# A change to a kernel

A Trainium2 kernel in raw Bass. Each change is traced through the code before it is run; then its result is given, and at the end why.

## The inputs

From the reference program:

~~~python
kernel_name = 'mk_gnn_resnorm_d1_gnn_r16_6e1e0a'
~~~

The reference program's inputs, by name, type and shape:

~~~text
x: float32 [3125, 128]
src: int32 [103125]
dst: int32 [103125]
L0_gnn_Wq1: float32 [128, 512]
L0_gnn_bq1: float32 [512]
L0_gnn_Wk1: float32 [128, 512]
L0_gnn_bk1: float32 [512]
L0_gnn_Wv1: float32 [128, 512]
L0_gnn_bv1: float32 [512]
L0_gnn_Ws1: float32 [128, 512]
L0_gnn_bs1: float32 [512]
L0_gnn_Wq2: float32 [512, 256]
L0_gnn_bq2: float32 [256]
L0_gnn_Wk2: float32 [512, 256]
L0_gnn_bk2: float32 [256]
L0_gnn_Wv2: float32 [512, 256]
L0_gnn_bv2: float32 [256]
L0_gnn_Ws2: float32 [512, 128]
L0_gnn_bs2: float32 [128]
~~~

## The kernel

This version passes the check below. Parts that the changes do not touch are left out, as marked.

~~~python
import math
from contextlib import ExitStack
import concourse.bass as bass
import concourse.mybir as mybir
F32 = mybir.dt.float32
F16 = mybir.dt.float16
BF16 = mybir.dt.bfloat16
I32 = mybir.dt.int32
ALU = mybir.AluOpType
ACT = mybir.ActivationFunctionType
AX = mybir.AxisListType
N = 3125
TP = 125
NT = N // TP
C = 128
H1, H2 = 4, 2
# ... lines 17 to 20 left out
CP = NCH // CG
PT = 4
PW = PT * TP
PIECES = [(a, min(a + PW, N)) for a in range(0, N, PW)]
NP = len(PIECES)
JW = 4 * C
JPIECES = [(a, min(a + JW, N)) for a in range(0, N, JW)]
FB = 16
CUTS = ((0, 512), (512, 1024), (1024, 1536), (1536, 2048), (2048, 2432), (2432, 2816), (2816, N))
# ... lines 30 to 33 left out
LEAD = 5
# ... lines 35 to 40 stand in the diff
STORES_AT = {(14, 0): ((0, 6),), (14, 1): ((6, 12),), (24, 1): ((12, 18),), (NT, 0): ((18, 23), (23, NT))}
NORMS_AT = {(13, h, k): (6 * h + k - 1,) for h in range(2) for k in range(1, 7)}
NORMS_AT.update({(24, h, k): tuple(range(12 + 6 * h + k - 1, min(23, 12 + 6 * h + k))) for h in range(2) for k in range(1, 7)})
ROW_SPLIT = ((0, 112), (112, TP))
WD = 6
CB = 160
CA = -(-N // CB)
ROWS = WD * CA
WB = 6
KW = 2
PAIR = 2
BIG = 1.5 * 2.0 ** 23
NBAT = -(-N // (WD * WB))
# ... lines 54 to 56 left out
PER_BANK = 512 // CB
# ... lines 58 to 64 stand in the diff
LOGS = 4
UNIT_BANKS = 3
SOON = 4
LOG_SPLIT = ((0, 112), (112, ROWS))
SLOW = 3
MID = 1600.0
FAR = 300.0
STEEP = 2.0 ** 100
NO_COUNT = 2.0 ** -60
SCALE = float(C) ** -0.5
TINY = 1e-30
NO_EDGE = 1e28
P_UP = 2.0 ** 14
LOG_P_UP = math.log(P_UP)
V_UP = 2.0 ** 12
EXPONENT = 0x7F800000
INVERSE = 254 << 23
# ... lines 82 to 84 left out
def wait(eng, sem, value):
    if not (isinstance(value, int) and value <= 0):
        eng.wait_ge(sem, value)
# ... lines 88 to 91 left out
def build(nc, x, src, dst, Wq1, bq1, Wk1, bk1, Wv1, bv1, Ws1, bs1,
          Wq2, bq2, Wk2, bk2, Wv2, bv2, Ws2, bs2, out):
    mask_dram = nc.dram_tensor("mask_scratch", (NBAT * WB * WD, CA * CB), F32, kind="Internal").ap()
    hT_dram = nc.dram_tensor("hT_scratch", (C, H1, N), F32, kind="Internal").ap()
    with ExitStack() as ctx:
        def sb(name, shape, dt=F32):
            return ctx.enter_context(nc.sbuf_tensor(name, shape, dt))
        ident = sb("ident", [C, C])
        s_seen = ctx.enter_context(nc.semaphore("wait_seen"))
        room = sb("room", [C, H1 * N])
        spare = sb("spare", [C, 3 * H1 * H2 * C])
        hT = room[:, :].rearrange("c (k n) -> c k n", k=H1)
        second = {
            "W": [spare[:, i * H1 * H2 * C:(i + 1) * H1 * H2 * C].rearrange("c (k n) -> c k n", k=H1) for i in range(3)],
            "rows": sb("scale_rows2", [C, 3, H2 * C]),
            "v_back": sb("v_back2", [C, H2 * C]),
            "cols": sb("bias_cols2", [C, 2, H2]),
            "h_top": sb("h_top", [C, H1]),
            "s_w": ctx.enter_context(nc.semaphore("w2_loaded")),
            "s_rows": ctx.enter_context(nc.semaphore("bias2_rows_loaded")),
            "s_cols": ctx.enter_context(nc.semaphore("bias2_columns_loaded")),
            "s_h": [ctx.enter_context(nc.semaphore(f"h_loaded{p}")) for p in range(len(H_PIECES))],
        }
        with ExitStack() as lay:
            def sb1(name, shape, dt=F32):
                return lay.enter_context(nc.sbuf_tensor(name, shape, dt))
            layer1 = {
# ... lines 119 to 123 left out
                "Wq": sb1("Wq1_sb", [C, 1, H1 * C]),
                "Ws": sb1("Ws1_sb", [C, 1, H1 * C]),
# ... lines 126 to 134 stand in the diff
            layer2 = {
                "featT": hT,
                "KT": sb2("KT2", [C, H2, 2, N], F16),
                "V": sb2("V2", [C, NT, H2, 2, C], F16),
                "v_back": second["v_back"],
                "Wq": second["W"][1],
# ... lines 141 to 147 stand in the diff
            stats = sb2("stats", [TP, NT, 6])
            projections2(nc, x, bs2, xres, bv2, Ws2, layer2, second, ident, mask, mask_dram, s_first2, s_cleared2)
            attention(nc, 2, H2, H1, layer2, mask_dram, ident, s_seen, xres=xres, y=xres, stats=stats, out=out,
                      mask=mask, s_cleared=s_cleared2)
class Scales:
    def __init__(self, nc, sb, sem, layer, H, KC, W, v_row, bias_cols, v_back, abs_w, abs_rows, top_b, up, bank, ident):
        self.nc, self.H, self.KC, self.W = nc, H, KC, W
        self.v_row, self.cols = v_row, bias_cols
        self.v_back, self.abs_w, self.bank, self.ident = v_back, abs_w, bank, ident
        self.top = sb(f"feature_max{layer}", [C, KC])
        self.top_b = top_b
# ... lines 159 to 190 left out
    def power(self, dve, link, to, of):
        link(dve.tensor_scalar(to.bitcast(I32), of.bitcast(I32), EXPONENT, None, ALU.bitwise_and))
    def inverse(self, dve, link, to, of, sem=None):
        link(dve.tensor_scalar(to.bitcast(I32), of.bitcast(I32), -1, INVERSE, ALU.mult, ALU.add), sem)
# ... lines 195 to 221 left out
    def scale_columns(self, dve, link):
        H = self.H
# ... lines 224 to 231 left out
        eng.wait_ge(self.s_scaled, 4)
# ... lines 233 to 239 stand in the diff
            return ctx.enter_context(nc.sbuf_tensor(name, shape, dt))
        def sem(name):
            return ctx.enter_context(nc.semaphore(name))
# ... lines 243 to 246 left out
        k_room = L["room"]
        xres = k_room[0:TP, 0:NT * C].rearrange("p (t c) -> p t c", c=C)
# ... lines 249 to 256 stand in the diff
        row_iota, col_iota = sb("row_iota", [C, ROWS], F16), sb("col_iota", [C, CB], F16)
        log = sb("log", [ROWS, LOGS, WB * CB])
# ... lines 259 to 265 left out
        last_i, last = sb("last_i", [CP, CG], I32), sb("last", [CP, CG])
# ... lines 267 to 269 left out
        chunk_i, start_i = sb("chunk_i", [C, WG], I32), sb("start_i", [C, WG], I32)
# ... lines 271 to 276 stand in the diff
        digit = late(16, 3, F32)[:, 0:WG * SLOTS]
# ... lines 278 to 295 left out
        bank = [banks[:, i, :] for i in range(8)]
# ... lines 297 to 307 left out
        s_in, s_inp, s_many = sem("inside_ready"), sem("inside_in_psum"), sem("many_ready")
        s_hot, s_cnt, s_log = sem("hot_ready"), sem("count_in_psum"), sem("logarithm_ready")
        s_stored = [sem(f"mask_stored{i}") for i in range(LOGS)]
        s_pad = sem("value_pad_cleared")
        s_part, s_parts = sem("bias_part_chain"), sem("bias_parts_ready")
        s_up, s_hi = sem("unit_in_psum"), sem("unit_hi_ready")
        s_lowp, s_lo = sem("unit_low_in_psum"), sem("unit_low_ready")
# ... lines 315 to 320 stand in the diff
        scales = Scales(nc, sb, sem, 1, H1, 1, (Wk_sb, L["Wq"], Wv_sb), bv_sb,
# ... lines 322 to 326 left out
        EB, LIST_BANK, COUNT_BANK = (5, 6), 4, 7
        LOG_STORED = 16 * len(LOG_SPLIT)
# ... lines 329 to 336 left out
        def psum_values(kind, n):
            return (list_psum(kind, n).rearrange("e (k w) -> e w k", k=KW)
# ... lines 339 to 344 stand in the diff
        def col_hot(b, n):
# ... lines 346 to 349 left out
        def window_counts(u, j, rows=C):
# ... lines 351 to 367 left out
        with nc.Block() as block:
            @block.sync
            def _(sp):
# ... lines 371 to 383 left out
                with nc.allow_non_contiguous_dma("small bias columns"):
                    sp.dma_start(bk_sb[:, :], bk.rearrange("(h c) -> c h", c=C)).then_inc(s_bias, 16)
                    sp.dma_start(L["bq"][:, :], bq.rearrange("(h c) -> c h", c=C)).then_inc(s_bias, 16)
                sp.dma_start(L["bs"][:, :], bs.partition_broadcast(TP)).then_inc(s_late, 16)
# ... lines 388 to 393 stand in the diff
                            sp.dma_start(second["W"][i], W2[i].rearrange("(k c) n -> c k n", c=C)).then_inc(second["s_w"], 16)
                        for i in range(3):
                            sp.dma_start(second["rows"][:, i, :], b2[i].partition_broadcast(C)).then_inc(second["s_rows"], 16)
# ... lines 397 to 411 left out
            def _(act):
# ... lines 413 to 420 left out
                def unit(m, part):
                    psum, *to = unit_parts(m)
                    act.wait_ge((s_up, s_lowp)[part], m + 1)
                    kind, t = order[m]
# ... lines 425 to 438 stand in the diff
                    ins.then_inc((s_hi, s_lo)[part], 1)
# ... lines 440 to 451 left out
                for b in range(NBAT):
                    if b in LISTS_AT:
                        column_values(LISTS_AT.index(b) + 1)
                    if b == ROOT_AT:
# ... lines 456 to 461 stand in the diff
                    if low_of(b) is not None:
                        unit(low_of(b), 1)
                act.wait_ge(s_many, 1)
                is_many = act.value_load(many[0:1, 0:1], min_val=0, max_val=1)
                with act.If(is_many > 0):
# ... lines 467 to 471 left out
                    def general_store(b, u):
# ... lines 473 to 476 left out
                        for r0, r1 in LOG_SPLIT:
                            act.dma_start(stores[bass.ds(b, 1), r0:r1, :, :].rearrange("n p w b -> (n p) w b"),
                                          log[r0:r1, u, :].rearrange("p (w b) -> p w b", b=CB)).then_inc(s_gstored, 16)
                        act.wait_ge(s_gstored, b * LOG_STORED + LOG_STORED)
                    general_store(0, 0)
# ... lines 482 to 487 stand in the diff
                          allow_small_or_imprecise_dtypes=True).then_inc(s_const, 1)
# ... lines 489 to 549 left out
            def _(dve):
                chain = [0]
                def link(ins, sem=None):
                    chain[0] += sem is None
                    ins.then_inc(sem or s_dve, 1)
                    dve.wait_ge(sem or s_dve, chain[0] if sem is None else 1)
# ... lines 556 to 616 left out
                for b in range(NBAT):
# ... lines 618 to 636 left out
                    if b == HIDDEN_AT:
# ... lines 638 to 640 left out
                        dve.wait_ge(s_h_row, 1)
                        dve.tensor_tensor(h_row, h_row, abs_rows[0:1, 2, :], ALU.add).then_inc(s_h_row, 1)
# ... lines 643 to 648 stand in the diff
                        link(dve.scalar_tensor_tensor(valid, row_v, 0.0, valid, ALU.is_ge, ALU.mult))
                        dve.tensor_reduce(inside[:, :], valid, AX.X, ALU.add).then_inc(s_in, 1)
# ... lines 651 to 654 left out
                def ends_on_partitions(which):
                    for n, (of, g0, g1) in enumerate(e_groups):
                        if of == which:
                            dve.wait_ge(s_ep, n + 1)
# ... lines 659 to 664 stand in the diff
# ... lines 665 to 684 left out
                    with dve.Fori(0, NBAT) as b:
                        general_hots(b, 0, 0)
                        with dve.Fori(0, NCH // SLOW // 2) as c:
                            for u in range(2):
# ... lines 689 to 694 stand in the diff
# ... lines 695 to 745 left out
                for b in range(NBAT):
# ... lines 747 to 763 left out
                    if b == HIDDEN_AT + 1:
# ... lines 765 to 767 left out
                        for k in range(H1):
# ... lines 769 to 774 stand in the diff
# ... lines 775 to 823 left out
def projections2(nc, x, bs2, xres, bv, Ws, L, second, ident, mask, mask_dram, s_first, s_cleared):
    hT, KT, V = L["featT"], L["KT"], L["V"]
    with ExitStack() as ctx:
        def sb(name, shape, dt=F32):
            return ctx.enter_context(nc.sbuf_tensor(name, shape, dt))
        def sem(name):
            return ctx.enter_context(nc.semaphore(name))
        Wk_sb, _, Wv_sb = second["W"]
        up, cols, s_h = second["rows"], second["cols"], second["s_h"]
        bk_sb = cols[:, 0, :]
        bv_sb = sb("bv2_sb", [C, H2 * C])
        k_now, v_now = sb("k_now2", [C, 2, JW]), sb("v_now2", [C, 2, H2, C])
        bank = [ctx.enter_context(nc.psum_tensor(f"proj_bank{i}", [C, 512], F32)) for i in range(5)]
# ... lines 837 to 844 left out
        with nc.Block() as block:
            @block.sync
            def _(sp):
                sp.dma_start(bv_sb[:, :], bv.partition_broadcast(C)).then_inc(s_bv, 16)
                for r0, r1 in ROW_SPLIT:
                    sp.dma_start(xres[r0:r1, :, :], x.rearrange("(t p) c -> p t c", p=TP)[r0:r1, :, :]).then_inc(s_x, 16)
# ... lines 851 to 857 stand in the diff
# ... lines 858 to 878 left out
            def _(dve):
                chain = [0]
                def link(ins, sem=None):
                    chain[0] += sem is None
                    ins.then_inc(sem or s_dve, 1)
                    dve.wait_ge(sem or s_dve, chain[0] if sem is None else 1)
# ... lines 885 to 897 left out
                for p, (a, b) in enumerate(JPIECES):
# ... lines 899 to 903 left out
                    for t in blocks_in((a, b)):
# ... lines 905 to 911 left out
                        if t >= CLEAR_FROM and t - CLEAR_FROM < NP:
# ... lines 913 to 919 stand in the diff
# ... lines 920 to 944 left out
def attention(nc, layer, H, KC, L, mask_dram, ident, s_seen, done=(), hT_dram=None, hT=None, second=None, xres=None, y=None, stats=None, out=None,
              mask=None, s_cleared=None):
    v_back2 = second and second["v_back"]
    featT, KT, V, v_back, Wq, Ws, bq = (L[n] for n in ("featT", "KT", "V", "v_back", "Wq", "Ws", "bq"))
    W = H * C if layer == 1 else C
    with ExitStack() as ctx:
        def sb(name, shape, dt=F32):
            return ctx.enter_context(nc.sbuf_tensor(f"{name}_l{layer}", shape, dt))
        def bank(name):
            return ctx.enter_context(nc.psum_tensor(f"{name}_l{layer}", [C, 512], F32))
        def sem(name):
            return ctx.enter_context(nc.semaphore(f"{name}_l{layer}"))
# ... lines 957 to 970 stand in the diff
        piece_max = sb("piece_max", [TP, 2, NP])
# ... lines 972 to 977 left out
        S = [bank(f"score{i}") for i in range(3)]
# ... lines 979 to 986 stand in the diff
# ... lines 987 to 993 left out
# ... lines 994 to 1013 stand in the diff
# ... lines 1014 to 1024 left out
        def score_bank(h, p):
            return S[(p + h % 2) % 3]
# ... lines 1027 to 1038 left out
        with nc.Block() as block:
            @block.sync
            def _(sp):
# ... lines 1042 to 1048 stand in the diff
                    sp.dma_start(hT_dram[:, :, bass.ds(t * TP, TP)], rowsT[:, :].rearrange("c (h n) -> c h n", h=H)
                                 ).then_inc(s_stored, 16)
# ... lines 1051 to 1067 left out
                def tile(t, i, parity):
                    for h in range(H):
# ... lines 1070 to 1081 left out
                        if layer == 1 and h == 0 and not is_first(t):
# ... lines 1083 to 1095 stand in the diff
                    sp.wait_ge(s_score, NP * NT * H)
                    sp.wait_ge(s_stored, 16 * (NT - 1))
# ... lines 1098 to 1104 left out
            def _(pool):
                def query_parts(n, u):
                    pool.wait_ge(s_qs, n + 1).then_inc(s_seen, 1)
                    pool.tensor_copy(QT[:, u, 0, 0:TP], q_now[:, u, :]).then_inc(s_qh, 1)
                    pool.wait_ge(s_qh, n + 1)
                    pool.tensor_tensor(QT[:, u, 1, 0:TP], q_now[:, u, :], QT[:, u, 0, 0:TP], ALU.subtract).then_inc(s_q, 1)
# ... lines 1111 to 1119 left out
                def finish(t, h):
# ... lines 1121 to 1134 left out
                    else:
                        pool.wait_ge(s_out, s)
                        pool.tensor_tensor(y[:, bass.ds(t, 1), :].rearrange("p a c -> p (a c)"), o, rows[:, :],
# ... lines 1138 to 1148 stand in the diff
                            finish(t, h - 1)
                        elif not is_first(t):
                            finish(t - 1, H - 1)
                        if exists(ahead(t, h, 3)[0]):
                            query_parts(s + 3, (h + 3) % 2)
# ... lines 1154 to 1161 stand in the diff
                over_tiles(tile)
                finish(NT - 1, H - 1)
            @block.scalar
            def _(act):
# ... lines 1166 to 1220 left out
                act.mul(bq_s[:, :], bq[:, :], SCALE).then_inc(s_bq, 1)
# ... lines 1222 to 1233 stand in the diff
                    if c < len(HALVES):
# ... lines 1235 to 1240 left out
            @block.vector
# ... lines 1242 to 1253 stand in the diff
                    if h == 0:
                        dve.wait_ge(s_cleared, NP * (s // H) + p + 1)
                    if p == 0:
                        wait(dve, s_max, s - 1)
# ... lines 1258 to 1264 stand in the diff
                        dve.wait_ge(s_masked, NP * (s + 1))
                        dve.tensor_reduce(neg_top[:, :], piece_max[:, h % 2, :], AX.X, ALU.max, negate=True).then_inc(s_top1, 1)
                        dve.wait_ge(s_top1, s + 1)
                        wait(dve, s_w2, s - 1)
                        dve.tensor_scalar(neg_max[:, h % 2:h % 2 + 1], neg_top[:, :], LOG_P_UP, None, ALU.add).then_inc(s_max, 1)
# ... lines 1270 to 1290 left out
                def value_sum(s, h):
                    dve.wait_ge(s_fv, ND * (s + 1))
                    wait(dve, s_out, s - 1)
# ... lines 1294 to 1327 stand in the diff
                        dve.bn_stats(stats[:, t, :], y[:, t, :]).then_inc(s_stats, 1)
# ... lines 1329 to 1340 left out
                def tile(t, i, parity):
                    for h in range(H):
                        s = t * H + h
                        for k in range(NP):
# ... lines 1345 to 1352 left out
                            if (h, k) in CLEAR_AT:
                                piece = CLEAR_AT[h, k]
# ... lines 1355 to 1360 stand in the diff
                                for n, (a, b) in enumerate(NORM_GROUPS[:-1]):
# ... lines 1362 to 1365 left out
                            if k == 0 and h == 1:
                                dve.wait_ge(s_sp, t + 1)
                                wait(dve, s_out, t * H)
                                if layer == 1:
# ... lines 1370 to 1393 stand in the diff
                over_tiles(tile)
# ... lines 1395 to 1402 left out
            def _(pe):
# ... lines 1404 to 1409 left out
                def scores(s, h, p):
# ... lines 1411 to 1415 left out
                    for n, (i, j) in enumerate(products):
                        last = pe.matmul(score_bank(h, p)[:, 0:b - a], QT[:, h % 2, i, :], KT[:, h, j, a:b],
# ... lines 1418 to 1430 stand in the diff
                    for h in range(H):
                        last = pe.transpose(B_skip[:, h * TP:(h + 1) * TP], rows[:, h * C:(h + 1) * C], ident[0:TP, 0:TP])
                    last.then_inc(s_rp, 1)
                def transposes(s, h, q):
                    wait(pe, s_t, NQ * s + q - 1)
                    pe.wait_ge(s_exp, EP * (s + 1))
                    for i, b in enumerate(blocks_in(CUTS[ND + q])):
                        w = width_of(b)
# ... lines 1439 to 1451 stand in the diff
                    return pe.matmul(O[:, 0:C], lo, V[:, b, h, 0, :], start=False, stop=stop, skip_group_check=True)
# ... lines 1453 to 1468 left out
                def tile(t, i, parity):
                    for h in range(H):
                        s = t * H + h
                        for k in range(NP):
# ... lines 1473 to 1487 left out
                            if layer == 1 and k == 4 and h == 0 and not is_first(t):
# ... lines 1489 to 1506 stand in the diff
                    rows_transposed(NT - 1)
_INS = ["x", "src", "dst"] + ["L0_gnn_" + a + b + n for n in "12" for a, b in
                              (("W", "q"), ("b", "q"), ("W", "k"), ("b", "k"), ("W", "v"), ("b", "v"), ("W", "s"), ("b", "s"))]
def kernel(**inputs):
# ... lines 1511 to 1516 left out
    for name in _INS:
        a = _np.ascontiguousarray(inputs[name])
        arrays[f"in_{name}"] = a
        args.append(nc.dram_tensor(f"in_{name}", a.shape, _mybir.dt.from_np(a.dtype), kind="ExternalInput").ap())
# ... lines 1521 to 1524 left out
~~~

## The check

Each version is built for the chip and then run in the instruction-level simulator with its race detector on. The run must end, and the outputs must be finite and agree with the reference within bounds. A version can fail by a data race, a semaphore race, a deadlock, NaN or inf, wrong values, a read of memory that it has not written, or a refusal by the build. The simulator fills memory that was never written with NaN and refuses most reads of bytes that still belong to an earlier tile. The race detector takes semaphore waits and drains, with what follows from them, as order. Queue order serves between TensorE's matmuls and transposes, except in the row-tile case below; on another engine it does not order a compute instruction's write after an earlier compute instruction's read, whatever the distance. It also counts as data races, when nothing orders them, two engines on one PSUM bank and 32-partition quadrant, reads included; two matmuls from different row tiles of one tiling mode into one bank and quadrant; and two Pool instructions in which different Q7 cores both read or both write the same 16 partitions, the cores being counted from each operand's start partition. A wait on an engine's compute instruction covers its earlier compute instructions. Most reads of SBUF or PSUM bytes last written under another tensor's name are refused, padding included.

## Change 1, to the kernel above

~~~diff
--- before.py
+++ after.py
@@ -35,6 +35,7 @@
 H_LATE = (NT - 1) * TP
 H_PIECES = [(a, min(b, H_LATE)) for a, b in JPIECES if a < H_LATE]
 ROOT_BIAS = 127 << 22
+STEPS2 = 12
 FIRST = ((0, CUTS[1][1]), (CUTS[1][1], N))
 XRES_FROM, XRES_PER, CLEAR_FROM = 10, 2, 17
 NORM_GROUPS = ((0, 12), (12, 23), (23, NT))
@@ -58,7 +59,7 @@
 BANKS_PER = WB // PER_BANK
 PAIRS = 2
 LARGEST_AFTER, BOUNDS_AT, SCALE_AFTER, ROOT_AT, KV_FROM, CHECK_AFTER = 1, 2, 5, 6, 13, 31
-HIDDEN_AT, SECOND_AT = 13, 30
+HIDDEN_AT, SECOND_AT, ABS2_AT, BOUNDS2_AT, ROW_AT = 13, 26, 34, (37, 40, 43), 20
 SLOTS_AFTER, LISTS_AT = (11, 17, 23, 29), (13, 19, 25, 31)
 KEPT_BLOCKS = 10
 HOTS = 3
@@ -126,9 +127,14 @@
                 "bq": sb1("bq1_sb", [C, H1]),
                 "bs": sb1("bs1_sb", [TP, H1 * C]),
             }
+            mask = [sb1("mask_even", [TP, N])]
+            s_cleared1 = ctx.enter_context(nc.semaphore("mask1_first_cleared"))
             done = mask_and_projections(nc, x, src, dst, Wk1, bk1, Wv1, bv1, Wq1, bq1, Ws1, bs1,
-                                        ident, layer1, mask_dram, spare, second, (Wk2, Wq2, Wv2), (bk2, bq2, bv2))
-            attention(nc, 1, H1, 1, layer1, mask_dram, ident, s_seen, done, hT_dram=hT_dram, hT=hT, second=second)
+                                        ident, layer1, mask_dram, spare, second, (Wk2, Wq2, Wv2), (bk2, bq2, bv2),
+                                        mask[0], s_cleared1)
+            mask.append(sb1("mask_odd", [TP, N]))
+            attention(nc, 1, H1, 1, layer1, mask_dram, ident, s_seen, done, hT_dram=hT_dram, hT=hT, second=second,
+                      mask=mask, s_cleared=s_cleared1)
         with ExitStack() as lay:
             def sb2(name, shape, dt=F32):
                 return lay.enter_context(nc.sbuf_tensor(name, shape, dt))
@@ -141,7 +147,7 @@
                 "Ws": sb2("Ws2_sb", [C, H1, C]),
                 "bq": second["cols"][:, 1, :],
             }
-            mask = sb2("mask2", [TP, 2, N])
+            mask = [sb2("mask_even2", [TP, N]), sb2("mask_odd2", [TP, N])]
             s_first2 = [ctx.enter_context(nc.semaphore(f"mask2_first{n}")) for n in range(2)]
             s_cleared2 = ctx.enter_context(nc.semaphore("mask2_first_cleared"))
             xres = sb2("xres", [TP, NT, C])
@@ -233,7 +239,7 @@
     def wait_scaled(self, eng):
         eng.wait_ge(self.s_scaled, 6)
 def mask_and_projections(nc, x, src, dst, Wk, bk, Wv, bv, Wq, bq, Ws, bs,
-                         ident, L, mask_dram, spare, second, W2, b2):
+                         ident, L, mask_dram, spare, second, W2, b2, first_mask, s_cleared):
     xT, KT, V = L["featT"], L["KT"], L["V"]
     with ExitStack() as ctx:
         def sb(name, shape, dt=F32):
@@ -249,8 +255,9 @@
         up_at = (H1 - 1) * N
         up = k_room[:, up_at:up_at + 3 * H1 * C].rearrange("c (i n) -> c i n", i=3)
         top_b = k_room[:, 2 * N + 4 * H1 * C:2 * N + 4 * H1 * C + C].rearrange("c (k m) -> c k m", k=1)
-        bv_sb, abs_ws = (k_room[:, 2 * N + i * H1 * C:2 * N + (i + 1) * H1 * C] for i in range(2))
-        abs_bs, h_row = (k_room[0:1, 2 * N + i * H1 * C:2 * N + (i + 1) * H1 * C] for i in range(2, 4))
+        abs2 = k_room[:, 2 * N:2 * N + 3 * H1 * H2 * C].rearrange("c (i k n) -> c i k n", i=3, k=H1)
+        top2_at = up_at + 5 * H1 * C
+        top2 = k_room[:, top2_at:top2_at + H1 * C].rearrange("c (k m) -> c k m", k=H1)
         minus = sb("minus_ident", [C, C], F16)
         hot = sb("hot", [C, HOTS, PAIR * WB * KW * (ROWS + CB)], BF16)
         rel = sb("rel", [C, 2, NWP * KW, 2], F16)
@@ -271,6 +278,8 @@
         inside, many = sb("inside", [C, 1]), sb("many", [1, 1], I32)
         def late(t0, n, dt):
             return V[:, t0:t0 + n, :, :, :].rearrange("p t h a c -> p (t h a c)").bitcast(dt)
+        bv_sb, abs_ws, top_b = late(6, 1, F32), late(2, 1, F32), late(3, 1, F32)[:, 0:C].rearrange("c (k m) -> c k m", k=1)
+        abs_bs, h_row = (late(t, 1, F32)[0:1, :] for t in (4, 5))
         below = V[0:CP, 0:7, :, :, :].rearrange("p t h a c -> p (t h a c)").bitcast(BF16)[:, 0:CG * NWP
                                                                    ].rearrange("p (g w) -> p g w", g=CG)
         got = [late(KEPT_BLOCKS, 3, I32)[:, 0:WG * SLOTS], late(13, 3, I32)[:, 0:WG * SLOTS]]
@@ -315,6 +324,9 @@
         s_rows = sem("bias_rows_loaded")
         s_abs_skip, s_skip_bound = sem("skip_weights_abs_ready"), sem("skip_bound_in_psum")
         s_h_row, s_h_colp, s_h_top = sem("hidden_bound_row_ready"), sem("hidden_bound_in_psum"), sem("hidden_bound_ready")
+        s_top2, s_abs2, s_bound2, s_rows2 = (sem(n) for n in (
+            "hidden_bound_spread", "abs_weights2_ready", "bounds2_summed", "bound_rows2_ready"))
+        s_row, s_again, s_recleared = sem("first_mask_row_loaded"), sem("first_mask_row_reloaded"), sem("first_mask_row_recleared")
         s_ends, s_ends_list, s_ep, s_e = (sem(n) for n in ("edge_lists_loaded", "edge_lists_converted", "ends_in_psum", "ends_ready"))
         s_ghot, s_gfree, s_gcnt, s_glog, s_gstored = (sem(n) for n in (
             "general_hot_ready", "general_hot_free", "general_count_in_psum", "general_log_free", "general_mask_stored"))
@@ -339,6 +351,8 @@
                     .unsqueeze(3).broadcast_to([C, C, KW, 2]))
         def chunks_psum(n):
             return bank[COUNT_BANK if n == 0 else LIST_BANK]
+        def bound2():
+            return bank[LIST_BANK][:, 0:H2 * C]
         def row_hot(b, n):
             at = (b % PAIR * WB * KW + n) * ROWS
             return hot[:, b // PAIR % HOTS, at:at + C]
@@ -388,6 +402,11 @@
                 sp.dma_start(L["Ws"][:, 0, :], Ws).then_inc(s_late, 16)
                 blocks = mask_dram.rearrange("(w j) (a b) -> (j a) w b", j=WD, b=CB)
                 for b in range(NBAT):
+                    if b == ROW_AT:
+                        for i in range(-(-TP // (WB * WD))):
+                            sp.wait_ge(s_stored[i], LOG_STORED)
+                        for r0, r1 in ROW_SPLIT:
+                            sp.dma_start(first_mask[r0:r1, :], mask_dram[r0:r1, 0:N]).then_inc(s_row, 16)
                     if b == SECOND_AT:
                         sp.wait_ge(s_h_row, 2)
                         for i in range(3):
@@ -425,14 +444,16 @@
                     if kind == "V" and part == 0:
                         if t < KEPT_BLOCKS:
                             act.wait_ge(s_start, 2)
+                            act.wait_ge(s_parts, 6)
+                            act.wait_ge(s_h_row, 2)
+                            act.wait_ge(s_h_colp, 1)
                         else:
                             act.wait_ge(s_pad, 1)
                     if kind == "K":
                         h = t // NP
                         if h >= H1 - 2:
                             act.wait_ge(s_parts, 6)
-                            act.wait_ge(s_h_row, 2)
-                            act.wait_ge(s_h_colp, 1)
+                            act.wait_ge(s_bound2, 3)
                         ins = act.activation(to[part], psum, ACT.Identity, bias=bk_sb[:, h:h + 1])
                     else:
                         ins = act.copy(to[part], psum)
@@ -456,6 +477,12 @@
                         scales.root(act)
                     if b == KV_FROM:
                         scales.wait_scaled(act)
+                    if ABS2_AT <= b < ABS2_AT + 3:
+                        i = b - ABS2_AT
+                        act.wait_ge(second["s_w"], 48)
+                        act.wait_ge(second["s_rows"], 48)
+                        act.activation(abs2[:, i, :, :], second["W"][i], ACT.Abs).then_inc(s_abs2, 1)
+                        act.activation(second["rows"][:, i, :], second["rows"][:, i, :], ACT.Abs).then_inc(s_abs2, 1)
                     logarithm(b)
                     if b in unit_of:
                         unit(unit_of[b], 0)
@@ -482,6 +509,10 @@
                     with act.Fori(0, NBAT // PAIRS) as i:
                         for u in range(PAIRS):
                             general_store(PAIRS * i + (u + 1), (u + 1) % PAIRS)
+                    act.wait_ge(s_cleared, NP)
+                    for r0, r1 in ROW_SPLIT:
+                        act.dma_start(first_mask[r0:r1, :], mask_dram[r0:r1, 0:N]).then_inc(s_again, 16)
+                    act.wait_ge(s_again, 16 * len(ROW_SPLIT))
             @block.gpsimd
             def _(pool):
                 pool.iota(first_dst, [[WD, NWP]], base=-int(MID), channel_multiplier=0,
@@ -643,6 +674,16 @@
                     if b == HIDDEN_AT + 5:
                         dve.wait_ge(s_h_colp, 1)
                         dve.tensor_copy(second["h_top"][:, :], bank[LIST_BANK][:, 0:H1]).then_inc(s_h_top, 1)
+                    if b == HIDDEN_AT + 6:
+                        dve.wait_ge(s_h_top, 1)
+                        dve.wait_ge(s_parts, 6)
+                        dve.tensor_copy(top2, second["h_top"][:, :].unsqueeze(2).broadcast_to([C, H1, C])).then_inc(s_top2, 1)
+                    if b - 6 in BOUNDS2_AT:
+                        i = BOUNDS2_AT.index(b - 6)
+                        rows2 = second["rows"][:, i, :]
+                        dve.wait_ge(s_abs2, 6)
+                        dve.wait_ge(s_bound2, i + 1)
+                        dve.scalar_tensor_tensor(rows2, bound2(), TINY, rows2, ALU.max, ALU.add).then_inc(s_rows2, 1)
                     if b == CHECK_AFTER:
                         dve.wait_ge(s_list, 2 * WG)
                         link(dve.tensor_scalar(valid, row_v, float(ROWS), None, ALU.is_lt))
@@ -659,6 +700,12 @@
                             to = (row_of, col_of)[which].rearrange("e (p g) -> e g p", g=CG)[:, g0:g1, :]
                             dve.tensor_copy(to, bank[EB[n % 2]][0:CE, 0:(g1 - g0) * CP].rearrange("e (g p) -> e g p", p=CP)
                                             ).then_inc(s_e, 1)
+                dve.wait_ge(s_row, 16 * len(ROW_SPLIT))
+                for a, b in CUTS:
+                    dve.scalar_tensor_tensor(first_mask[:, a:b], first_mask[:, a:b], STEEP, first_mask[:, a:b],
+                                             ALU.mult, ALU.min).then_inc(s_cleared, 1)
+                dve.wait_ge(s_cleared, NP)
+                dve.wait_ge(s_rows2, 3)
                 dve.wait_ge(s_many, 1)
                 is_many = dve.value_load(many[0:1, 0:1], min_val=0, max_val=1)
                 with dve.If(is_many > 0):
@@ -689,6 +736,10 @@
                                 dve.wait_ge(s_gfree, b * (NCH // SLOW) + (2 * c + u + 1))
                                 general_hots(b, 2 * c + u + 1, 1 - u)
                         dve.wait_ge(s_gfree, b * (NCH // SLOW) + NCH // SLOW)
+                    dve.wait_ge(s_again, 16 * len(ROW_SPLIT))
+                    dve.scalar_tensor_tensor(first_mask[:, :], first_mask[:, :], STEEP, first_mask[:, :],
+                                             ALU.mult, ALU.min).then_inc(s_recleared, 1)
+                    dve.wait_ge(s_recleared, 1)
             @block.tensor
             def _(pe):
                 pe.wait_ge(s_const, 3)
@@ -769,6 +820,15 @@
                             last_mm = pe.matmul(bank[LIST_BANK][:, k:k + 1], h_row[:, k * C:(k + 1) * C], ident[0:1, 0:1],
                                                 start=True, stop=True)
                         last_mm.then_inc(s_h_colp, 1)
+                    if b in BOUNDS2_AT:
+                        i = BOUNDS2_AT.index(b)
+                        pe.wait_ge(s_top2, 1)
+                        pe.wait_ge(s_abs2, 2 * i + 1)
+                        pe.wait_ge(s_many, 1)
+                        wait(pe, s_rows2, i)
+                        for k in range(H1):
+                            last_mm = pe.matmul(bound2(), top2[:, k, :], abs2[:, i, k, :], start=k == 0, stop=k == H1 - 1)
+                        last_mm.then_inc(s_bound2, 1)
                     if b == CHECK_AFTER + 1:
                         pe.wait_ge(s_in, 1)
                         pe.wait_ge(s_const, 4)
@@ -851,7 +911,7 @@
                 sp.dma_start(bs_sb[:, :], bs2.partition_broadcast(TP)).then_inc(s_x, 16)
                 for n, (a, b) in enumerate(FIRST):
                     for r0, r1 in ROW_SPLIT:
-                        sp.dma_start(mask[r0:r1, 0, a:b], mask_dram[r0:r1, a:b]).then_inc(s_first[n], 16)
+                        sp.dma_start(mask[0][r0:r1, a:b], mask_dram[r0:r1, a:b]).then_inc(s_first[n], 16)
             @block.scalar
             def _(act):
                 act.dma_start(L["Ws"][:, :, :], Ws.rearrange("(k c) n -> c k n", c=C)).then_inc(s_late, 16)
@@ -913,7 +973,7 @@
                             piece = t - CLEAR_FROM
                             a_p, b_p = CUTS[piece]
                             dve.wait_ge(s_first[next(i for i, cols in enumerate(FIRST) if a_p < cols[1])], 16 * len(ROW_SPLIT))
-                            dve.scalar_tensor_tensor(mask[:, 0, a_p:b_p], mask[:, 0, a_p:b_p], STEEP, mask[:, 0, a_p:b_p],
+                            dve.scalar_tensor_tensor(mask[0][:, a_p:b_p], mask[0][:, a_p:b_p], STEEP, mask[0][:, a_p:b_p],
                                                      ALU.mult, ALU.min).then_inc(s_cleared, 1)
                 value_low(NT - 1)
                 dve.wait_ge(s_cleared, NP)
@@ -957,14 +1017,10 @@
         q_now = sb("q_now", [C, 2, TP])
         QT = sb("QT", [C, 2, 2, C], F16)
         bq_s = sb("bq_scaled", [C, H])
-        mask_ready = mask is not None
-        if not mask_ready:
-            mask = sb("mask", [TP, 2, N])
         prob = sb("prob", [TP, 2, N])
         parts = sb("prob_parts", [C, 2, FB * C], F16)
         flipped = sb("prob_flipped", [C, 2, 2, FB, C], F16)
         probT = sb("probT", [C, NQ, 2, 3, C], F16)
-        feat_now = sb("feat_now", [C, KC, TP])
         skip = sb("skip", [TP, W])
         rows = skip if layer == 1 else sb("rows", [TP, W])
         rowsT = sb("rowsT", [C, H * TP])
@@ -979,8 +1035,6 @@
         T = [bank(f"transposed{i}") for i in range(2)]
         O, B_q, B_skip = bank("output"), bank("query"), bank("skip_rows")
         s_mask = [[sem(f"mask_{which}_loaded{j}") for j in range(H)] for which in ("even", "odd")]
-        s_cleared = s_cleared or sem("mask_cleared")
-        s_feat = sem("feat_ready")
         s_bq, s_clean, s_padded = sem("query_bias_ready"), sem("pads_cleared"), sem("weights_padded")
         s_qp, s_qs, s_qh, s_q = (sem(n) for n in ("query_in_psum", "query_scaled", "query_hi_ready", "query_ready"))
         s_score, s_masked = sem("score_ready"), sem("score_masked")
@@ -994,20 +1048,14 @@
         s_sp, s_skip = sem("skip_in_psum"), sem("skip_ready")
         if layer == 1:
             s_rp, s_r, s_stored = (sem(n) for n in ("rowsT_in_psum", "rowsT_ready", "rowsT_stored"))
-            s_abs2, s_top2, s_bound2 = sem("abs_weights2_ready"), sem("hidden_bound_spread"), sem("bounds2_summed")
-            s_chain2, s_up2, s_scaled2 = sem("scale2_chain"), sem("scales2_ready"), sem("weights2_scaled")
-            room2 = flipped[:, :, :, :, :].rearrange("c u a b k -> c (u a b k)").bitcast(F32)
-            abs2 = room2[:, 0:3 * H1 * H2 * C].rearrange("c (i k n) -> c i k n", i=3, k=H1)
-            top2 = room2[:, 3 * H1 * H2 * C:3 * H1 * H2 * C + H1 * C].rearrange("c (k m) -> c k m", k=H1)
+            s_chain2, s_scaled2 = sem("scale2_chain"), sem("weights2_scaled")
             rows2 = second["rows"]
-            bound2 = [O[:, 0:H2 * C], O[:, H2 * C:2 * H2 * C], B_skip[:, 0:H2 * C]]
         else:
             moments, dev, eps = sb("moments", [TP, NT, 2]), sb("dev", [TP, NT]), sb("eps", [TP, 1])
             s_stats, s_mom, s_dev, s_inv, s_normed, s_outd = (sem(n) for n in (
                 "row_stats_ready", "moments_ready", "deviation_ready", "inverse_deviation_ready", "rows_normed", "out_stored"))
         s_steps, s_w2 = sem("weight_steps"), sem("weight_ready")
         EP = len(EXP_PARTS)
-        s_first = [sem("mask_first_a"), sem("mask_first_b")]
         PART_PIECES = ((0, 1), (2, 3), (4, 5), (6,)) if layer == 1 else ((0, 1, 2, 3), (4, 5, 6))
         MASK_PARTS = [(CUTS[pieces[0]][0], CUTS[pieces[-1]][1]) for pieces in PART_PIECES]
         CLEAR_AT = ({(0, 2): 0, (0, 5): 1, (1, 2): 2, (1, 5): 3, (2, 1): 4, (2, 4): 5, (2, 6): 6} if layer == 1 else
@@ -1042,7 +1090,7 @@
                 def load_mask(t, parity, j):
                     a, b = MASK_PARTS[j]
                     for r0, r1 in ROW_SPLIT:
-                        sp.dma_start(mask[r0:r1, parity, a:b], mask_dram[bass.ds(t * TP + r0, r1 - r0), a:b]
+                        sp.dma_start(mask[parity][r0:r1, a:b], mask_dram[bass.ds(t * TP + r0, r1 - r0), a:b]
                                      ).then_inc(s_mask[parity][j], 16)
                 def store_rowsT(t):
                     sp.wait_ge(s_r, t + 1)
@@ -1083,13 +1131,8 @@
                             store_rowsT(t - 1)
                 if done:
                     sp.sem_clear(done)
-                for n, (a, b) in enumerate(() if mask_ready else FIRST):
-                    for r0, r1 in ROW_SPLIT:
-                        sp.dma_start(mask[r0:r1, 0, a:b], mask_dram[r0:r1, a:b]).then_inc(s_first[n], 16)
                 for j in range(H):
                     load_mask(1, 1, j)
-                if layer == 1:
-                    sp.wait_ge(s_bound2, 3)
                 flips(0, 0)
                 over_tiles(tile)
                 if layer == 1:
@@ -1138,11 +1181,9 @@
                                            ALU.add).then_inc(s_out, 1)
                 def weights_scaled(i):
                     w = second["W"][i]
-                    pool.wait_ge(s_up2, 1)
+                    pool.wait_ge(s_chain2, STEPS2)
                     pool.tensor_tensor(w, w, rows2[:, i, :].unsqueeze(1).broadcast_to([C, H1, H2 * C]), ALU.mult).then_inc(s_scaled2, 1)
                 def tile(t, i, parity):
-                    wait(pool, s_sp, t)
-                    pool.tensor_copy(feat_now[:, :, :], featT[:, :, bass.ds(t * TP, TP)]).then_inc(s_feat, 1)
                     for h in range(H):
                         s = t * H + h
                         if h > 0:
@@ -1154,8 +1195,8 @@
                         tn, hn = ahead(t, h, 1)
                         if exists(tn):
                             low_parts(s + 1, hn)
-                        if layer == 1 and h == 1 and 1 <= t <= 3:
-                            weights_scaled((0, 2, 1)[t - 1])
+                        if layer == 1 and h == 1 and 2 <= t <= 4:
+                            weights_scaled((0, 2, 1)[t - 2])
                 for n in range(3):
                     query_parts(n, n % 2)
                 low_parts(0, 0)
@@ -1222,12 +1263,6 @@
                 act.wait_ge(s_bq, 1)
                 for n in range(3):
                     query(n, n % H)
-                    if layer == 1 and n == 1:
-                        act.wait_ge(second["s_w"], 48)
-                        act.wait_ge(second["s_rows"], 48)
-                        for i in range(3):
-                            act.activation(abs2[:, i, :, :], second["W"][i], ACT.Abs).then_inc(s_abs2, 1)
-                            act.activation(rows2[:, i, :], rows2[:, i, :], ACT.Abs).then_inc(s_abs2, 1)
                 act.wait_ge(s_clean, len(T) + layer)
                 for c in range(EP):
                     exponentials(0, 0, c)
@@ -1242,12 +1277,9 @@
             def _(dve):
                 def clear_mask(t, p):
                     a, b = CUTS[p]
-                    if t == 0:
-                        dve.wait_ge(s_first[next(n for n, cols in enumerate(FIRST) if a < cols[1])], 16 * len(ROW_SPLIT))
-                    else:
-                        j = next(j for j, pieces in enumerate(PART_PIECES) if p in pieces)
-                        dve.wait_ge(s_mask[t % 2][j], 16 * len(ROW_SPLIT) * ((t + 1) // 2))
-                    piece = mask[:, t % 2, a:b]
+                    j = next(j for j, pieces in enumerate(PART_PIECES) if p in pieces)
+                    dve.wait_ge(s_mask[t % 2][j], 16 * len(ROW_SPLIT) * ((t + 1) // 2))
+                    piece = mask[t % 2][:, a:b]
                     dve.scalar_tensor_tensor(piece, piece, STEEP, piece, ALU.mult, ALU.min).then_inc(s_cleared, 1)
                 def masked_scores(s, h, p, parity):
                     a, b = CUTS[p]
@@ -1258,7 +1290,7 @@
                     if p < ND:
                         wait(dve, s_flo, ND * (s - 2) + p + 1)
                     dve.wait_ge(s_score, NP * s + p + 1).then_inc(s_seen, 1)
-                    dve.tensor_tensor_reduce(out=prob[:, h % 2, a:b], in0=score_bank(h, p)[0:TP, 0:b - a], in1=mask[:, parity, a:b],
+                    dve.tensor_tensor_reduce(out=prob[:, h % 2, a:b], in0=score_bank(h, p)[0:TP, 0:b - a], in1=mask[parity][:, a:b],
                                              scale=1.0, scalar=-3.0e38, op0=ALU.add, op1=ALU.max,
                                              accum_out=piece_max[:, h % 2, p:p + 1]).then_inc(s_masked, 1)
                     if p == NP - 1:
@@ -1294,34 +1326,38 @@
                     dve.tensor_copy(summed[:, h % 2, :], O[0:TP, C:2 * C]).then_inc(s_low, 1)
                     dve.wait_ge(s_low, s + 1)
                     dve.tensor_tensor(summed[:, h % 2, :], O[0:TP, 0:C], summed[:, h % 2, :], ALU.add).then_inc(s_sum, 1)
-                def scale_rows2():
-                    done2 = [0]
-                    def link(ins):
-                        done2[0] += 1
-                        ins.then_inc(s_chain2, 1)
-                        dve.wait_ge(s_chain2, done2[0])
-                    def power(to, of):
-                        link(dve.tensor_scalar(to.bitcast(I32), of.bitcast(I32), EXPONENT, None, ALU.bitwise_and))
-                    def inverse(to, of):
-                        return dve.tensor_scalar(to.bitcast(I32), of.bitcast(I32), -1, INVERSE, ALU.mult, ALU.add)
-                    r, back = [rows2[:, i, :] for i in range(3)], v_back2[:, :]
-                    for i in range(3):
-                        dve.wait_ge(s_bound2, i + 1)
-                        dve.wait_ge(s_abs2, 6)
-                        ins = dve.scalar_tensor_tensor(r[i], bound2[i], TINY, r[i], ALU.max, ALU.add)
-                    link(ins)
-                    power(r[0], r[0])
-                    link(inverse(r[0], r[0]))
-                    link(dve.tensor_tensor(r[0], r[1], r[0], ALU.mult))
-                    power(r[0], r[0])
-                    link(dve.tensor_scalar(r[0].bitcast(I32), r[0].bitcast(I32), 1, None, ALU.arith_shift_right))
-                    link(dve.tensor_scalar(r[0].bitcast(I32), r[0].bitcast(I32), ROOT_BIAS, None, ALU.add))
-                    power(r[0], r[0])
-                    link(inverse(r[1], r[0]))
-                    power(back, r[2])
-                    link(inverse(r[2], back))
-                    link(dve.tensor_scalar(r[2], r[2], V_UP, None, ALU.mult))
-                    dve.tensor_scalar(back, back, 1.0 / (V_UP * P_UP), None, ALU.mult).then_inc(s_up2, 1)
+                def power(to, of):
+                    return dve.tensor_scalar(to.bitcast(I32), of.bitcast(I32), EXPONENT, None, ALU.bitwise_and)
+                def inverse(to, of):
+                    return dve.tensor_scalar(to.bitcast(I32), of.bitcast(I32), -1, INVERSE, ALU.mult, ALU.add)
+                def scale_step(n):
+                    k, q, v = (rows2[:, i, :] for i in range(3))
+                    back = v_back2[:, :]
+                    wait(dve, s_chain2, n)
+                    if n == 0:
+                        power(k, k).then_inc(s_chain2, 1)
+                    if n == 1:
+                        inverse(k, k).then_inc(s_chain2, 1)
+                    if n == 2:
+                        dve.tensor_tensor(k, q, k, ALU.mult).then_inc(s_chain2, 1)
+                    if n == 3:
+                        power(k, k).then_inc(s_chain2, 1)
+                    if n == 4:
+                        dve.tensor_scalar(k.bitcast(I32), k.bitcast(I32), 1, None, ALU.arith_shift_right).then_inc(s_chain2, 1)
+                    if n == 5:
+                        dve.tensor_scalar(k.bitcast(I32), k.bitcast(I32), ROOT_BIAS, None, ALU.add).then_inc(s_chain2, 1)
+                    if n == 6:
+                        power(k, k).then_inc(s_chain2, 1)
+                    if n == 7:
+                        inverse(q, k).then_inc(s_chain2, 1)
+                    if n == 8:
+                        power(back, v).then_inc(s_chain2, 1)
+                    if n == 9:
+                        inverse(v, back).then_inc(s_chain2, 1)
+                    if n == 10:
+                        dve.tensor_scalar(v, v, V_UP, None, ALU.mult).then_inc(s_chain2, 1)
+                    if n == 11:
+                        dve.tensor_scalar(back, back, 1.0 / (V_UP * P_UP), None, ALU.mult).then_inc(s_chain2, 1)
                 def row_norm(t, step):
                     if step == 0:
                         dve.wait_ge(s_out, H * (t + 1))
@@ -1355,6 +1391,8 @@
                                 if exists(t + CLEAR_AHEAD[piece]):
                                     clear_mask(t + CLEAR_AHEAD[piece], piece)
                             weights(s, h, k)
+                            if layer == 1 and t == 1 and h * NP + k < STEPS2:
+                                scale_step(h * NP + k)
                             if layer == 2:
                                 if t > 0 and h == 0 and k in (4, 5):
                                     row_norm(t - 1, k - 4)
@@ -1370,24 +1408,17 @@
                                     wait(dve, s_rp, t)
                                 add = L["bs"][:, :] if layer == 1 else xres[:, bass.ds(t, 1), :].rearrange("p a c -> p (a c)")
                                 dve.tensor_tensor(skip[:, :], B_skip[0:TP, 0:W], add, ALU.add).then_inc(s_skip, 1)
+                dve.memset(QT[:, :, :, TP:C], 0.0).then_inc(s_padded, 1)
+                dve.memset(probT[:, :, :, :, TP:C], 0.0).then_inc(s_padded, 1)
+                dve.memset(parts[96:C, :, :], 0.0).then_inc(s_clean, 1)
+                for bank_t in T:
+                    dve.memset(bank_t[:, :], 0.0).then_inc(s_clean, 1)
                 if layer == 2:
                     dve.memset(eps[:, :], EPS_NORM).then_inc(s_clean, 1)
-                if layer == 1:
-                    dve.tensor_copy(top2, second["h_top"][:, :].unsqueeze(2).broadcast_to([C, H1, C])).then_inc(s_top2, 1)
-                dve.memset(QT[:, :, :, TP:C], 0.0).then_inc(s_padded, 1)
-                dve.memset(probT[:, :, :, :, TP:C], 0.0).then_inc(s_padded, 1)
-                for bank_t in T:
-                    dve.memset(bank_t[:, :], 0.0).then_inc(s_clean, 1)
-                dve.memset(parts[96:C, :, :], 0.0).then_inc(s_clean, 1)
-                if not mask_ready:
-                    for q in range(NP):
-                        clear_mask(0, q)
                 for q in range(NP):
                     masked_scores(0, 0, q, 0)
                 for q in range(LEAD):
                     masked_scores(1, 1, q, 0)
-                if layer == 1:
-                    scale_rows2()
                 if layer == 2:
                     for q in PART_PIECES[0]:
                         clear_mask(1, q)
@@ -1418,13 +1449,12 @@
                                          start=n == 0, stop=n == len(products) - 1)
                     last.then_inc(s_score, 1)
                 def skip_product(t):
-                    pe.wait_ge(s_feat, t + 1)
                     if layer == 1:
                         wait(pe, s_r, t)
                     else:
                         wait(pe, s_skip, t)
                     for k in range(KC):
-                        last = pe.matmul(B_skip[0:TP, 0:W], feat_now[:, k, :], Ws[:, k, :], start=k == 0, stop=k == KC - 1)
+                        last = pe.matmul(B_skip[0:TP, 0:W], featT[:, k, t * TP:(t + 1) * TP], Ws[:, k, :], start=k == 0, stop=k == KC - 1)
                     last.then_inc(s_sp, 1)
                 def rows_transposed(t):
                     pe.wait_ge(s_out, H * (t + 1))
@@ -1439,13 +1469,6 @@
                         last = pe.transpose(flip_bank(h, q)[0:w, i * TP:(i + 1) * TP], prob[:, h % 2, b * C:b * C + w],
                                             ident[0:TP, 0:TP])
                     last.then_inc(s_tp, 1)
-                def bounds2():
-                    pe.wait_ge(s_abs2, 6)
-                    pe.wait_ge(s_top2, 1)
-                    for i in range(3):
-                        for k in range(H1):
-                            last = pe.matmul(bound2[i], top2[:, k, :], abs2[:, i, k, :], start=k == 0, stop=k == H1 - 1)
-                        last.then_inc(s_bound2, 1)
                 def product(h, b, hi, lo, start=False, stop=False):
                     pe.matmul(O[:, 0:2 * C], hi, V[:, b, h, :, :].rearrange("p a c -> p (a c)"),
                               start=start, stop=False, skip_group_check=True)
@@ -1489,18 +1512,14 @@
                                 rows_transposed(t - 1)
                             if k == 6 and h == 0:
                                 skip_product(t)
-                pe.wait_ge(s_padded, 2)
                 query(0, 0, 0)
                 query(1, 0, 1)
+                pe.wait_ge(s_padded, 2)
                 for q in range(NP):
                     scores(0, 0, q)
-                    if layer == 1 and q == len(S) - 1:
-                        bounds2()
                 query(2, *ahead(0, 0, 2))
                 for q in range(LEAD):
                     scores(1, 1, q)
-                if layer == 1:
-                    pe.wait_ge(s_chain2, 1)
                 over_tiles(tile)
                 flipped_values(NT * H - 1, H - 1, ND - 1)
                 if layer == 1:
~~~

### Trace

1. The hunks in order.
- Constants: `STEPS2 = 12`, `SECOND_AT` 30 to 26, new `ABS2_AT`, `BOUNDS2_AT`, `ROW_AT`.
- `build`: `mask_even` [125,3125] allocated before the mask phase, `mask_odd` after it, `s_cleared1`; layer 2 gets two mask tensors.
- Mask phase views: `abs2` and `top2` in `k_room`; `bv_sb`, `abs_ws`, `top_b`, `abs_bs`, `h_row` move to V blocks 6, 2, 3, 4, 5; seven semaphores.
- SP: loads the first mask row at batch 20.
- ACT: V units below block 10 take the old guards, K units of heads 2 and 3 wait `s_bound2` 3; Abs at batches 34 to 36; reload in the general branch.
- DVE: `top2` at 19, `rows2` at 43, 46, 49; seven mask clears; reclear in the general branch.
- PE: bound matmuls at 37, 40, 43 in bank 4.
- `attention`: `feat_now`, `s_feat`, `s_first`, `bounds2` and `scale_rows2` removed; `scale_step` added; PE reads `featT` directly; setup order changed.

2. Is every row of the early load stored? A batch holds `WB * WD` = 36 rows, so 125 rows need batches 0 to 3. The loop covers i = 0..3, each waiting for 32, which is two stores of 16. With four log slots, batch i+4 uses slot i again. The log-reuse wait is in omitted lines, so exactly which stores make the first 32 cannot be read there. At batch 20 SP has already gone through several rounds of those slots. Later stores go to other rows. The source width is 20*160 = 3200, above 3125.

3. Is `first_mask` ordered on DVE? `dve.wait_ge(s_row, 16 * len(ROW_SPLIT))` waits for 32, both DMAs. Seven disjoint in-place pieces give `s_cleared` 7. In attention tile 0 needs p+1, at most 7; tile 1 starts at 8, from `clear_mask`. Removing the seven `clear_mask(0, q)` calls therefore leaves the count the same.

4. Can the general branch overwrite `mask_dram` while SP still reads it? DVE makes general hots only after `dve.wait_ge(s_cleared, NP)`, which follows `s_row`. The general counts and stores come from those hots, so the read is over. ACT then waits `s_cleared` 7, reloads and waits `s_again` 32; DVE waits for the same 32 and reclears. The two engines do not wait on each other in a cycle: of `s_cleared` ACT needs only the 7 that came before the `If`, and DVE makes all the hots that ACT's stores need before it waits `s_again`.

5. Do the room views fit? `abs2` runs from 6250 over 3072 words to 9322, below `up_at` = 9375. `up` ends at 10911. `top2` runs from 9375+2560 = 11935 to 12447, inside 12500. Layer-1 heads 2 and 3 begin at 6250 and 9375, so these are the heads guarded by `h >= H1 - 2`. `s_bound2` 3 covers the PE reads of `abs2` and `top2`; `s_parts` 6 stays. DVE reads PSUM and `rows2`, not these views.

6. Do the V-block views clash? One block is 1024 two-byte elements, 512 fp32, equal to `H1 * C`. V units below 10 wait `s_parts` 6, `s_h_row` 2 and `s_h_colp` 1, the guards that the K units had for the same views. `below` also lies in blocks 0 to 6 on partitions 0:CP. Its length `CG*NWP`, and the place of the `bv_sb` DMA, are in omitted lines. If `below` reached block 6 and the DMA came early, they would clash; no printed line shows it. The stages that use the new views in blocks 2 to 5 come after the list starts.

7. Bound matmuls. ACT at 34 to 36 waits `s_w` 48 and `s_rows` 48, three DMAs each; SP issued those at 26. Each pass gives `s_abs2` two increments, and PE waits 1, 3, 5, the Abs of matrix i. DVE waits 6 before reading the rows. PE overwrites bank 4 at 40 only after `s_rows2` 1. The first write at 37 waits `s_many`; list reads on ACT were at batch 31 at the latest, and ACT's Abs at 34, which PE waits for, follows them.

8. Does that handshake deadlock? PE at 40 needs DVE iteration 43. The hot ring holds 3 pairs: batches 42 and 43 use slot 21 % 3 = 0, last used by 36 and 37, already consumed. PE at 43 needs DVE 46, pair 23, slot 2, last used by 40 and 41: consumed. DVE 49 is pair 24, slot 0, last used by 42 and 43; its `s_bound2` 3 comes from PE 43. No cycle among PE and DVE. ACT would block if a K unit of head 2 or 3 stood before batch 43. `order` is omitted; there are 14 K units of heads 0 and 1 and 25 V units to fill batches 13 onward, so room exists.

9. V unit at batch 18: ACT has issued `logarithm(18)` before it and waits `s_h_colp`. PE gives that at 14, from DVE's row at 13. With three unit banks PE has a batch of slack.

10. `top2`: the DVE writer at 19 waits its own `s_h_top` 1 and `s_parts` 6; PE waits `s_top2`. `SECOND_AT` 26 keeps `sp.wait_ge(s_h_row, 2)`; other uses of `spare` are omitted.

11. `scale_step`: at t = 1, `h * NP + k` gives 0..6 for h = 0 and 7..11 for h = 1, all twelve. Step n waits `s_chain2` n, so each dependent DVE step is ordered. The operations match the old list one by one, ending with `back`. Pool waits for 12 at tiles 2, 3, 4, each matrix once, so it never sees half-made rows.

12. Removed waits. `s_bound2` on SP and `s_chain2` on PE protected `flipped`, O and B_skip as scratch for the bounds; nothing uses them so now. `s_feat` protected `feat_now`, which is gone. `featT` was completed in the previous block, and it is fp32 as `feat_now` was. B_skip reuse remains behind `s_r` or `s_skip`. The slice `t * TP:(t + 1) * TP` takes a Python t, since `s_mask[t % 2]` already indexes a list by it.

13. Setup. Both queries write B_q and do not read the QT pads; `s_padded` 2 stands before the first `scores`. `s_clean` still reaches 3 in layer 1 (parts and two banks) and 4 in layer 2 with `eps`, matching `len(T) + layer`. ACT's exponentials precede the first transposes, so the order of the memsets does not matter there.

14. Space. Attention keeps two masks and loses `feat_now`. The mask phase grows by 12500 bytes. It has no `prob` (25000), `parts` (8192) or `flipped` (16384) but has `hot` (40320) and `log` (15360); other tensors are omitted, so a total cannot be formed.

15. Weighing: no printed line gives a certain fault. The riskiest new access is the K unit writing over `abs2` and `top2`, closed by `act.wait_ge(s_bound2, 3)`. What remains is the mask-phase space, and the overlap of the V views with `below`. The forecast is a pass.

Verdict before the run: it passes the check (chance of passing: 73 in 100).

### Result

The version passed the check. It also gave the right result on a Trainium2 chip.

## Why change 1 passed

A near version failed with a data race:

~~~text
RaceCondition: Serialization hazard (Pool instruction with Q7 core 6 writing SBUF partitions 96-111 then Pool instruction with Q7 core 0 writing SBUF partitions 96-111): the earlier instruction is Pool instruction #46 and engine Pool is only synchronized with Pool instructions through #45 when the current instruction issues; two Q7 cores both reading, or both writing, the same 16 SBUF partitions at the same time can corrupt data and hang the Pool engine (seen on trn2 hardware). Make the Pool engine wait for the earlier instruction's completion before it issues the current one.
Earlier instruction:
[cut]
~~~

From that version to this one:

~~~diff
--- before.py
+++ after.py
@@ -1198,8 +1198,6 @@
                         if layer == 1 and h == 1 and 2 <= t <= 4:
                             weights_scaled((0, 2, 1)[t - 2])
-                for n in range(2):
+                for n in range(3):
                     query_parts(n, n % 2)
-                pool.memset(parts[96:C, :, :], 0.0).then_inc(s_clean, 1)
-                query_parts(2, 0)
                 low_parts(0, 0)
                 over_tiles(tile)
@@ -1413,10 +1411,11 @@
                 dve.memset(QT[:, :, :, TP:C], 0.0).then_inc(s_padded, 1)
                 dve.memset(probT[:, :, :, :, TP:C], 0.0).then_inc(s_padded, 1)
-                for q in range(NP):
-                    masked_scores(0, 0, q, 0)
+                dve.memset(parts[96:C, :, :], 0.0).then_inc(s_clean, 1)
                 for bank_t in T:
                     dve.memset(bank_t[:, :], 0.0).then_inc(s_clean, 1)
                 if layer == 2:
                     dve.memset(eps[:, :], EPS_NORM).then_inc(s_clean, 1)
+                for q in range(NP):
+                    masked_scores(0, 0, q, 0)
                 for q in range(LEAD):
                     masked_scores(1, 1, q, 0)
~~~

The riskiest spot is clearing the pad rows `parts[96:C, :, :]` during attention setup, because its operand starts at partition 96. In the near version this was a Pool instruction placed after `query_parts(n, n % 2)` for n = 0 and 1. By the settled rule, Q7 cores count from the operand's start partition, so core 0 writes 96-111 in that memset. In a `QT[:, u, ...]` write starting at 0, core 6 writes them.

The message names exactly that pair of cores. Instruction #46 is likely the subtract `pool.tensor_tensor(QT[:, u, 1, 0:TP], ...)` of n = 1. The wait `pool.wait_ge(s_qh, n + 1)` covers the copy before it, likely #45, but nothing makes Pool wait for `s_q` before the memset. The two tensors differ; the conflict is over cores and partitions, as the message and the check state.

Here `dve.memset(parts[96:C, :, :], 0.0).then_inc(s_clean, 1)` puts the clear on the Vector engine, and the printed Pool setup has no start-96 operand. The count still closes: two banks and `parts` give 3 in layer 1, and `eps` gives 4 in layer 2, as `act.wait_ge(s_clean, len(T) + layer)` asks before the exponentials.

The rest holds through `s_bound2` 3, `s_rows2` and `s_row` 32.

The trace in hindsight. The forecast was right. Step 13 came nearest to the near version's fault: it counted `s_clean` to 3 and 4, but did not ask which engine clears `parts` or how Q7 cores are counted from partition 96. Steps 5, 7, 8 and 11 closed the larger changes with correct numbers. Steps 2, 6, 8, 9, 10 and 14 leaned on left-out lines: log-slot waits, the extent of `below`, `order`, unit-bank timing, other uses of `spare`, and total space. Step 12 inferred a Python `t` on PE from a DVE function. The pass settles that the build accepts space and slice, and that the checked run showed no clash or deadlock. It does not tell whether that run took the general branch.

To carry over. When a setup clear that starts at a partition other than 0 is put on Pool or moved between engines, count the Q7 cores from each operand's start partition, look for a completion wait on the preceding Pool instruction, and recount the semaphore it feeds.
